# A change to a kernel

A Trainium2 kernel in raw Bass. Each change is traced through the code before it is run; then its result is given, and at the end why.

## The inputs

From the reference program:

~~~python
kernel_name = 'mk_macaron_d2_jaxref_r8_332c07'
~~~

The reference program's inputs, by name, type and shape:

~~~text
L0_attn_x: float32 [4, 1024, 128]
L0_attn_w_qkv: float32 [3072, 128]
L0_attn_w_out: float32 [128, 1024]
L0_attn_b_out: float32 [128]
L0_ffn_ln1_weight: float32 [128]
L0_ffn_ln1_bias: float32 [128]
L0_ffn_ln2_weight: float32 [128]
L0_ffn_ln2_bias: float32 [128]
L0_ffn_qkv_weight: float32 [192, 128]
L0_ffn_proj_weight: float32 [128, 128]
L0_ffn_router_weight: float32 [8, 128]
L0_ffn_moe_w1: float32 [8, 128, 256]
L0_ffn_moe_w2: float32 [8, 256, 128]
L1_attn_A: float32 [32, 32]
L1_attn_Bm: float32 [32, 128]
L1_attn_C: float32 [128, 32]
L1_attn_D: float32 [128, 128]
L1_attn_ln_w: float32 [128]
L1_attn_ln_b: float32 [128]
L1_attn_W1: float32 [512, 128]
L1_attn_b1: float32 [512]
L1_attn_W2: float32 [128, 512]
L1_attn_b2: float32 [128]
L1_ffn_w1: float32 [512, 128]
L1_ffn_b1: float32 [512]
L1_ffn_w2: float32 [128, 512]
L1_ffn_b2: float32 [128]
~~~

## The kernel

This version passes the check below. Parts that the changes do not touch are left out, as marked.

~~~python
import concourse.bass as bass
from concourse import mybir
from contextlib import ExitStack
F32 = mybir.dt.float32
F16 = mybir.dt.float16
U32 = mybir.dt.uint32
ALU = mybir.AluOpType
ACT = mybir.ActivationFunctionType
AX = mybir.AxisListType
NB, SEQ, D = 4, 1024, 128
GROUPS = SEQ // 128
EPS = 1e-5
MASKED = -1e30
ONE = 1
# ... lines 15 to 21 left out
FC = 4
STATE = 32
def causal_moe_ffn(nc, S, tag, s_weights, weights_loaded):
    x = S["x"]
    ident, lnw1, lnb1, lnw2, lnb2 = S["ident"], S["lnw1"], S["lnb1"], S["lnw2"], S["lnb2"]
    wqkv, wproj, wrouter, w1, w2 = S["wqkv"], S["wproj"], S["wrouter"], S["moe1"], S["moe2"]
    minus_half, epsilon, expert_ids = S["minus_half"], S["epsilon"], S["expert_ids"]
    with ExitStack() as ctx:
        def sb(name, shape, dt=F32):
            return ctx.enter_context(nc.sbuf_tensor(f"{tag}_{name}", shape, dt))
        def bank(name):
            return ctx.enter_context(nc.psum_tensor(f"{tag}_{name}", [128, 512], F32))
        sems = []
        def sem(name):
            sems.append(ctx.enter_context(nc.semaphore(f"{tag}_{name}")))
            return sems[-1]
        stats, mv = sb("stats", [128, NB, 6]), sb("mv", [128, NB, 2])
# ... lines 39 to 50 left out
        after = sb("after", [128, NB, D])
# ... lines 52 to 71 left out
        s_up, s_h, s_down, s_add = sem("up_done"), sem("h_done"), sem("down_done"), sem("add_done")
        first = [sum(NB - u for u in range(t)) for t in range(NB)]
        def grp(t, g):
            return t[:, bass.ds(g, 1), :, :].rearrange("p a s d -> p (a s) d")
        with nc.Block() as block:
# ... lines 77 to 81 left out
            def _(pool):
# ... lines 83 to 85 left out
                def a1(g):
                    pool.wait_ge(s_stats, ONE + g + 1)
                    pool.wait_ge(s_xn1, ONE + g)
                    var = mv[:, :, 1]
                    pool.tensor_tensor(roots[:, 0, :], var, epsilon[:, 0:NB], ALU.add)
# ... lines 91 to 96 left out
                    pool.tensor_scalar(roots[:, 2, :], roots[:, 0, :], EPS, None, ALU.add)
# ... lines 98 to 100 left out
                def a2(g):
                    pool.wait_ge(s_stats2, ONE + g + 1)
                    pool.wait_ge(s_xn2, ONE + g)
                    pool.tensor_tensor(roots2[:, 0, :], mv2[:, :, 1], epsilon[:, 0:NB], ALU.add)
# ... lines 105 to 117 left out
                with pool.Fori(0, GROUPS - 1) as g:
# ... lines 119 to 121 left out
                a2(GROUPS - 1)
            @block.scalar
            def _(act):
# ... lines 125 to 149 left out
                def gelu(g, c):
                    act.wait_ge(s_up, ONE + CHUNKS * g + c + 1)
                    act.wait_ge(s_down, ONE + EXPERTS * g + (max(c - H_RING, -2)) // 2 + 1)
                    nc.scalar.activation(hT[c % H_RING][:, :], up[c % UP_RING][:, :],
                                         ACT.Gelu_apprx_tanh).then_inc(s_h, 1)
# ... lines 155 to 176 left out
                with act.Fori(0, GROUPS // 2 - 1) as i:
                    group(2 * i, 0, True, True)
                    group(2 * i + 1, 1, True, True)
                group(GROUPS - 2, 0, False, True)
                group(GROUPS - 1, 1, False, False)
            @block.tensor
            def _(pe):
                def turn_tiles(src, signal, bank=turn):
                    for s in range(NB):
                        last = nc.tensor.transpose(bank[:, s * 128:(s + 1) * 128], src[:, s, :], ident[:, :])
# ... lines 187 to 217 left out
                def up_products(g, b, e):
                    for c in (2 * e, 2 * e + 1):
                        pe.wait_ge(s_h, ONE + CHUNKS * g + max(c - UP_RING + 1, 0))
                        nc.tensor.matmul(up[c % UP_RING][:, :], w1[:, c * 128:(c + 1) * 128], x2T[b][:, :],
                                         start=True, stop=True).then_inc(s_up, 1)
                def down_products(g, e):
                    pe.wait_ge(s_h, ONE + CHUNKS * g + 2 * e + 2)
# ... lines 225 to 257 left out
                with pe.Fori(0, GROUPS // 2 - 1) as i:
                    group(2 * i, 0, True, True)
                    group(2 * i + 1, 1, True, True)
                group(GROUPS - 2, 0, False, True)
                group(GROUPS - 1, 1, False, False)
            @block.vector
            def _(dve):
                def v_stats(g):
                    xg = grp(x, g)
                    for s in range(NB):
                        dve.bn_stats(stats[:, s, :], xg[:, s, :])
                    dve.drain()
                    for s in range(NB):
                        last = dve.bn_aggr(mv[:, s, :], stats[:, s, :])
                    last.then_inc(s_stats, 1)
                def v_norm1(g, b):
                    dve.wait_ge(s_root, ONE + g + 1)
                    dve.wait_ge(s_turn1, ONE + g)
                    xg = grp(x, g)
                    for s in range(NB):
                        dve.tensor_scalar(hs[b][:, s, :], xg[:, s, :], mv[:, s, 0:1], roots[:, 1, s:s + 1],
                                          ALU.subtract, ALU.mult)
                    for s in range(NB):
                        last = dve.tensor_scalar(xn1[:, s, :], xg[:, s, :], mv[:, s, 0:1], roots[:, 4, s:s + 1],
                                                 ALU.subtract, ALU.mult)
                    last.then_inc(s_xn1, 1)
                def v_scores(g):
                    dve.drain()
                    dve.wait_ge(s_pairs, ONE + g + 1)
                    for t in range(NB):
                        n = NB - t
                        dve.tensor_reduce(scores[:, t:NB, :, t],
                                          pairs[:, first[t]:first[t] + n, :].rearrange("p s (h d) -> p s h d", d=HD0),
                                          AX.X, ALU.add)
# ... lines 292 to 298 left out
                def v_values(g):
                    dve.wait_ge(s_exp, ONE + g + 1)
                    dve.wait_ge(s_turn2, ONE + g)
                    dve.tensor_reduce(small[:, 1, :, :], probs[:, :, :, :], AX.X, ALU.add)
# ... lines 303 to 311 left out
                def v_heads(g):
# ... lines 313 to 315 left out
                    for t in range(1, NB):
                        n = NB - t
                        dve.tensor_tensor(pvs[:, t:NB, :], pvs[:, t:NB, :], pvs[:, first[t]:first[t] + n, :], ALU.add)
# ... lines 319 to 323 left out
                def v_after(g, b):
                    dve.wait_ge(s_proj, ONE + g + 1)
                    dve.tensor_tensor(after[:, :, :], turn[:, :].rearrange("p (s d) -> p s d", d=D),
                                      hs[b][:, :, :], ALU.add)
# ... lines 328 to 349 left out
                def v_weights(g, b):
                    dve.wait_ge(s_gexp, ONE + g + 1)
                    dve.tensor_reduce(gsmall[:, 1, :], gate[:, :, :], AX.X, ALU.add)
# ... lines 353 to 373 left out
                    dve.tensor_tensor(weight[b][:, :, :], pick[:, :, 0, :], pick[:, :, 1, :], ALU.add)
                    dve.drain()
                def add_expert(g, b, e):
                    dve.wait_ge(s_down, ONE + EXPERTS * g + e + 1)
                    dve.wait_ge(s_add, ONE + EXPERTS * g + e)
                    xg = grp(x, g)
                    for s in range(NB):
                        last = dve.scalar_tensor_tensor(xg[:, s, :], down[e % 2][:, s * 128:(s + 1) * 128],
                                                        weight[b][:, s, e:e + 1], xg[:, s, :],
                                                        ALU.mult, ALU.add)
                    last.then_inc(s_add, 1)
                def residual(g):
                    xg = grp(x, g)
                    dve.scalar_tensor_tensor(xg, after[:, :, :], 0.5, xg, ALU.mult, ALU.add)
# ... lines 388 to 408 left out
                def group(g, b, front, back):
                    if front:
                        v_stats(g + 2)
# ... lines 412 to 416 left out
                v_stats(0)
# ... lines 418 to 421 left out
                v_stats(1)
                for e in range(EXPERTS):
                    between(-1, 1, e, True, True)
                with dve.Fori(0, GROUPS // 2 - 1) as i:
                    group(2 * i, 0, True, True)
                    group(2 * i + 1, 1, True, True)
                group(GROUPS - 2, 0, False, True)
                group(GROUPS - 1, 1, False, False)
def load_second_half(nc, ctx, A, S, load):
    load("bin1", [128, FC * D], A["bin1"])
    load("bin2", [128, FC * 128], A["bin2"])
    load("rnnA", [128, STATE], A["rnnA"])
    load("rnnB", [D, STATE], A["rnnB"])
    load("rnnC", [STATE, D], A["rnnC"])
    load("rnnD", [128, D], A["rnnD"])
    load("mlp1", [128, FC * 128], A["mlp1"])
    load("mlp2", [128, FC * D], A["mlp2"])
    load("chunk_bias", [128, 2 * FC], A["chunk_bias"])
    load("rows", [128, 4, D], A["rows"].partition_broadcast(128))
def layouts_second_half(f):
    import numpy as np
    chunks_first = lambda w: w.reshape(FC, 128, -1).transpose(1, 0, 2).reshape(128, -1)
    return {
        "bin1": chunks_first(f("L1_ffn_w1")), "bin2": f("L1_ffn_w2"),
        "rnnA": np.pad(f("L1_attn_A").T, ((0, 128 - STATE), (0, 0))), "rnnB": f("L1_attn_Bm").T, "rnnC": f("L1_attn_C").T,
        "rnnD": f("L1_attn_D").T,
        "mlp1": f("L1_attn_W1").T, "mlp2": chunks_first(f("L1_attn_W2").T),
        "chunk_bias": np.concatenate([f("L1_ffn_b1").reshape(FC, 128).T, f("L1_attn_b1").reshape(FC, 128).T], 1),
        "rows": np.stack([f("L1_attn_ln_w"), f("L1_attn_ln_b"), f("L1_attn_b2"), f("L1_ffn_b2")]),
    }
def binarize(nc, S):
    with ExitStack() as ctx:
        sgn = ctx.enter_context(nc.sbuf_tensor("sgn", [128, 2, FC, 128], F32))
        alpha = ctx.enter_context(nc.sbuf_tensor("alpha", [128, FC + 1], F32))
# ... lines 456 to 459 left out
        with nc.Block() as block:
# ... lines 461 to 465 left out
            def _(dve):
                dve.tensor_reduce(alpha[:, 0:FC], w1, AX.X, ALU.add, apply_absolute_value=True)
                dve.tensor_reduce(alpha[:, FC:FC + 1], w2, AX.XY, ALU.add, apply_absolute_value=True)
                dve.drain()
                dve.tensor_scalar(alpha[:, 0:FC], alpha[:, 0:FC], 1.0 / D, None, ALU.mult)
                dve.tensor_scalar(alpha[:, FC:FC + 1], alpha[:, FC:FC + 1], 1.0 / (FC * 128), None, ALU.mult)
                dve.drain()
                dve.wait_ge(s_sign, 2)
                for i, w in enumerate((w1, w2)):
                    for c in range(FC):
                        a = alpha[:, c:c + 1] if i == 0 else alpha[:, FC:FC + 1]
# ... lines 477 to 479 left out
                for i, w in enumerate((w1, w2)):
                    dve.tensor_tensor(sgn[:, i, :, :], sgn[:, i, :, :], w, ALU.add).then_inc(s_bin, 1)
                rows = S["rows"]
                dve.tensor_tensor(rows[:, 1, :], rows[:, 1, :], rows[:, 2, :], ALU.add)
# ... lines 484 to 488 left out
            def _(pe):
                for i in range(2):
                    pe.wait_ge(s_bin, i + 1)
                    for c in range(FC):
                        last = nc.tensor.transpose(banks[i][:, c * 128:(c + 1) * 128], sgn[:, i, c, :],
                                                   S["ident"][:, :])
                    last.then_inc(s_turn, 1)
def second_half(nc, S, out, s_store, tag):
    x = S["x"]
    ident, rows, bias = S["ident"], S["rows"], S["chunk_bias"]
    rnnA, rnnB, rnnC, rnnD = S["rnnA"], S["rnnB"], S["rnnC"], S["rnnD"]
    minus_half = S["minus_half"]
    with ExitStack() as ctx:
        def sb(name, shape, dt=F32):
            return ctx.enter_context(nc.sbuf_tensor(f"{tag}_{name}", shape, dt))
        def bank(name):
            return ctx.enter_context(nc.psum_tensor(f"{tag}_{name}", [128, 512], F32))
        sems = []
        def sem(name):
            sems.append(ctx.enter_context(nc.semaphore(f"{tag}_{name}")))
            return sems[-1]
        NORMS = ("a", "p", "r", "z")
        FFNS = ("a", "r", "z")
        stats = {k: sb(f"stats_{k}", [128, NB, 6]) for k in NORMS}
        mv = {k: sb(f"mv_{k}", [128, NB, 2]) for k in NORMS}
        root = {k: sb(f"root_{k}", [128, 2, NB]) for k in NORMS}
        xn = {k: [sb(f"xn_{k}", [128, NB, D])] * 2 for k in ("a", "r", "z")}
        xn["p"] = [sb(f"xn_p{i}", [128, NB, D]) for i in range(2)]
        nT = {k: [sb(f"nT_{k}", [128, 512])] * 2 for k in ("a", "r", "z")}
        nT["p"] = [sb(f"nT_p{i}", [128, 512]) for i in range(2)]
        state = [sb(f"state{i}", [128, 512]) for i in range(2)]
        mixed = sb("mixed", [128, NB, D])
        resid = sb("resid", [128, NB, D])
        h_pre = [sb(f"h_pre{c}", [128, 512]) for c in range(FC)]
        h_post = [sb(f"h_post{c}", [128, 512]) for c in range(FC)]
        H = {"a": h_pre, "r": h_post, "z": h_post}
        scan = [bank(f"scan{i}") for i in range(2)]
        pre_misc, post_misc = bank("pre_misc"), bank("post_misc")
        up_pre, up_post = [bank(f"up_pre{i}") for i in range(2)], [bank(f"up_post{i}") for i in range(2)]
        MISC = {"a": pre_misc, "p": pre_misc, "r": post_misc, "z": post_misc}
        UP = {"a": up_pre, "r": up_post, "z": up_post + up_pre}
        W1 = {"a": S["bin1"], "r": S["mlp1"], "z": S["bin1"]}
        W2 = {"a": S["bin2"], "r": S["mlp2"], "z": S["bin2"]}
        BIAS = {"a": 0, "r": FC, "z": 0}
        s_stats = {k: sem(f"stats_{k}") for k in NORMS}
        s_root = {k: sem(f"root_{k}") for k in NORMS}
        s_xn = {k: sem(f"xn_{k}") for k in NORMS}
        s_turn = {k: sem(f"turned_{k}") for k in NORMS}
        s_nT = {k: sem(f"nT_{k}") for k in NORMS}
        s_up = {k: sem(f"up_{k}") for k in FFNS}
        s_h = {k: sem(f"h_{k}") for k in FFNS}
        s_down = {k: sem(f"down_{k}") for k in FFNS}
# ... lines 541 to 547 stand in the diff
                for s in sems:
                    sp.sem_inc(s, ONE)
                for g in range(GROUPS):
                    sp.wait_ge(s_x["z"], ONE + g + 1)
                    sp.dma_start(out[:, 128 * g:128 * (g + 1), :].rearrange("s p d -> p s d"),
                                 x[:, g, :, :]).then_inc(s_store, 16)
                sp.wait_ge(s_store, 16 * GROUPS)
# ... lines 555 to 608 stand in the diff
                                             rows[:, 3, :].unsqueeze(1).broadcast_to([128, NB, D]), ALU.mult, ALU.add)
# ... lines 610 to 621 stand in the diff
                    dve.tensor_tensor(resid[:, :, :], y[:, :, :],
                                      rows[:, 0, :].unsqueeze(1).broadcast_to([128, NB, D]), ALU.mult)
                    dve.drain()
                    dve.tensor_tensor(resid[:, :, :], resid[:, :, :],
                                      rows[:, 1, :].unsqueeze(1).broadcast_to([128, NB, D]), ALU.add)
                    dve.drain()
                    dve.tensor_tensor(grp(g), grp(g), resid[:, :, :], ALU.add)
                    dve.drain()
                def v_update_mlp(g):
                    dve.wait_ge(s_down["r"], ONE + g + 1)
# ... lines 632 to 740 stand in the diff
                def run(plan, t):
# ... lines 742 to 768 stand in the diff
                    if s == 0:
                        act.wait_ge(s_up[k], ONE + FC * g + c + 1)
                        if k == "z":
                            act.wait_ge(s_down["r"], ONE + g + 1)
                        else:
                            act.wait_ge(s_down["z" if k == "r" else "a"], ONE + g)
                    ins = nc.scalar.activation(H[k][c][:, s * 128:(s + 1) * 128],
                                               UP[k][c % len(UP[k])][:, s * 128:(s + 1) * 128], ACT.Gelu,
# ... lines 777 to 815 stand in the diff
HH = HEADS // 2
FINE = SEQ // BLK
NBLK = [FINE // 2 ** (l + 1) for l in range(1, LEVELS + 1)]
BASE = [FINE + sum(NBLK[:l]) for l in range(LEVELS)]
QBLK = 96
assert BASE[-1] + NBLK[-1] == QBLK - 1
COLS = [SEQ // 2 ** l for l in range(LEVELS + 1)]
COL0 = [sum(COLS[:l]) for l in range(LEVELS + 1)]
X_UP, M_UP, A_UP, N_UP, Y_UP, DEN_UP = 16.0, 16.0, 256.0, 256.0, 64.0, 64.0
ATT_EPS = 1e-8
MASK0 = -3e38
LEAST = 1e-20
LOW = 32
def attention_layouts(f):
    import numpy as np
    w = f("L0_attn_w_qkv").reshape(3, HEADS, HD, D).transpose(0, 2, 1, 3).reshape(3, HD, HEADS * D)
# ... lines 832 to 865 left out
def hierarchical_attention(nc, S, att):
    x, ident = S["x"], S["ident"]
    sel = S["att_sel"][:, :].rearrange("p (j h) -> p j h", h=HEADS)
    selT = S["att_selT"][:, :].rearrange("h (j p) -> h j p", p=128)
    with ExitStack() as ctx:
        sb = lambda n, shape, dt=F32: ctx.enter_context(nc.sbuf_tensor("at_" + n, shape, dt))
        bank = lambda n: ctx.enter_context(nc.psum_tensor("at_" + n, [128, 512], F32))
        sems = []
        def sem(n):
            sems.append(ctx.enter_context(nc.semaphore("at_" + n)))
            return sems[-1]
        stats, mv, root = sb("stats", [128, GROUPS, 6]), sb("mv", [128, GROUPS, 2]), sb("root", [128, 3, GROUPS])
        xn = sb("xn", [128, GROUPS, D])
# ... lines 879 to 896 left out
        den = xn[0:HEADS, :, :].rearrange("h g d -> h (g d)")
# ... lines 898 to 907 left out
        s_stats, s_root, s_xn = sem("stats"), sem("root"), sem("xn")
# ... lines 909 to 914 left out
        s_ahi, s_a4, s_y, s_yhi, s_ylo, s_out, s_x = (sem("a_hi"), sem("a4"), sem("y"), sem("y_hi"), sem("y_lo"),
# ... lines 916 to 918 left out
        s_mm, s_peak, s_allpeak, s_up, s_hi, s_lo = (ctx.enter_context(nc.semaphore("at_" + n)) for n in
# ... lines 920 to 946 left out
        def xs(s):
            return x[:, :, bass.ds(s, 1), :].rearrange("p g a d -> p g (a d)")
        def weight_use(u):
            c, r = divmod(u, 4)
            half, part = divmod(r, 2)
            return A_ORDER[c], half, 16 * A_ORDER[c] + 8 * part
        with nc.Block() as block:
# ... lines 954 to 958 left out
            def _(pool):
                def scales(s):
                    pool.wait_ge(s_stats, ONE + s + 1)
                    pool.wait_ge(s_xn, ONE + s)
                    pool.tensor_tensor(root[:, 0, :], mv[:, :, 1], S["epsilon"][:, 0:GROUPS], ALU.add)
                    pool.drain()
                    pool.tensor_tensor(root[:, 1, :], root[:, 0, :], S["minus_half"][:, 0:GROUPS], ALU.pow)
                    pool.drain()
                    pool.tensor_scalar(root[:, 2, :], root[:, 1, :], X_UP, None, ALU.mult).then_inc(s_root, 1)
                def pool_levels(s):
                    pool.wait_ge(s_xT, ONE + s + 1)
                    for l in range(1, LEVELS + 1):
                        v = xT[:, COL0[l - 1]:COL0[l - 1] + COLS[l - 1]].rearrange("p (t o) -> p t o", o=2)
                        last = pool.tensor_tensor(xT[:, COL0[l]:COL0[l] + COLS[l]], v[:, :, 0], v[:, :, 1], ALU.add)
# ... lines 973 to 975 left out
                    pool.tensor_tensor(xs(s), xs(s), S["att_bias"][:, :, :].broadcast_to([128, GROUPS, D]),
                                       ALU.add).then_inc(s_bias, 1)
                def all_peaks(i):
                    pool.wait_ge(s_peak, i + 1)
                    pool.partition_all_reduce(allpeak[:, 16 * i:16 * i + 16], peak[:, 16 * i:16 * i + 16], 128,
                                              bass.bass_isa.ReduceOp.max).then_inc(s_allpeak, 1)
# ... lines 982 to 985 left out
                with pool.Fori(0, NB - 1) as s:
# ... lines 987 to 989 left out
            def _(act):
# ... lines 991 to 1040 left out
                def hi_den(s):
                    act.wait_ge(s_dall, ONE + s + 1)
                    for src, q, up in den_parts():
                        nc.scalar.activation(den_hi[:, :, q].rearrange("h i q -> h q i"), src, ACT.Copy,
# ... lines 1045 to 1108 left out
                with act.Fori(0, NB - 1) as s:
# ... lines 1110 to 1112 left out
            def _(pe):
# ... lines 1114 to 1117 left out
                def rows(s, u):
# ... lines 1119 to 1121 left out
                    for j in range(4):
                        last = nc.tensor.transpose(b[:, 128 * j:128 * (j + 1)], xn[:, 4 * u + j, :], ident[:, :])
                    last.then_inc(s_tr, 1)
                def turn_values(s, u):
# ... lines 1126 to 1128 left out
                    for j in range(8):
                        src = keys[:, 16 * u + 2 * j:16 * u + 2 * j + 2, :, :].rearrange("p q e i -> p (q e i)")
                        last = nc.tensor.transpose(b[:, 128 * j:128 * (j + 1)], src, ident16[:, :])
                    last.then_inc(s_tr, 1)
                def xm(s, c, h):
                    src = lambda lo: keys[:, 32 * c:32 * c + 32, 2 * lo, :] if c < 2 else coarse_q[:, lo, :, :]
# ... lines 1135 to 1140 left out
                    for i, (w, lo) in enumerate((("Mhi", 0), ("Mhi", 1), ("Mlo", 0))):
                        last = nc.tensor.matmul(ring[n % RING][:, :], att[w][:, h * D:(h + 1) * D], src(lo),
                                                start=(i == 0), stop=(i == 2))
                    last.then_inc(s_xm, 1)
                def logits_of(s, blk):
# ... lines 1146 to 1149 left out
                    if q == 0:
                        pe.wait_ge(s_sread, ONE + 6 * s + max(k - 1, 0))
                        if k < 2:
                            pe.wait_ge(s_x, ONE + 8 * s)
# ... lines 1154 to 1163 left out
                def denominators(s, coarse):
                    pe.wait_ge(s_sums, ONE + 2 * s + coarse + 1)
                    q, n = (FINE, QBLK - FINE) if coarse else (0, FINE)
                    for i in range(BLK):
                        b, at = divmod(n * i, 512)
                        for m, (half, lo) in enumerate(((0, 0), (0, 1), (1, 0), (1, 1))):
                            last = nc.tensor.matmul(ring[2 * coarse + b][0:HEADS, at:at + n], sel[:, BLK * half + i, :],
# ... lines 1171 to 1193 left out
                def apply_weights(s, ck, half):
# ... lines 1195 to 1203 left out
                    for l in range(1, LEVELS + 1):
# ... lines 1205 to 1207 left out
                        if blk % 2 == 1:
                            cnt = (64 * (ck + 1) - start + step - 1) // step
                            jobs.append((BASE[l - 1] + blk // 2, i, cnt, start - 64 * ck, step))
                    for a, (q, i, cnt, at, step) in enumerate(jobs):
                        rhs = A4T[:, half, q // 2, :].rearrange("p (h i) -> p h i", i=BLK)[:, :, i:i + cnt]
                        last = nc.tensor.matmul(y[:, :, at:at + (cnt - 1) * step + 1:step], values[:, q // 2, q % 2, :], rhs,
                                                start=(a == 0), stop=(a == len(jobs) - 1), skip_group_check=True)
                    last.then_inc(s_y, 1)
                def project(s, t):
                    pe.wait_ge(s_ylo, ONE + 32 * s + 4 * (t + 1))
                    pe.wait_ge(s_x, ONE + 8 * s + max(t - 1, 0))
# ... lines 1219 to 1262 left out
                with pe.Fori(0, NB - 1) as s:
# ... lines 1264 to 1266 left out
            def _(dve):
                def statistics(s):
                    for g in range(GROUPS):
                        dve.bn_stats(stats[:, g, :], xs(s)[:, g, :])
                    dve.drain()
                    for g in range(GROUPS):
                        last = dve.bn_aggr(mv[:, g, :], stats[:, g, :])
# ... lines 1274 to 1305 left out
                def shift(s, k):
# ... lines 1307 to 1310 left out
                    src = sbk[j][:, :].rearrange("p (q i) -> p q i", i=BLK)
                    if k < 4:
                        dve.tensor_tensor(t, src, S["att_mask"][:, :].unsqueeze(1).broadcast_to([128, 32, BLK]),
                                          ALU.add).then_inc(s_sread, 1)
                        dve.drain()
                        src = t
# ... lines 1317 to 1336 left out
                def all_levels(s):
                    dv = den[:, :].rearrange("h (q i) -> h i q", i=BLK)
                    for k in range(2):
                        dve.wait_ge(s_den, ONE + 3 * s + k + 1)
                        b = ring[k][0:HEADS, :].rearrange("h (i q) -> h i q", q=FINE)
                        dve.tensor_scalar(dv[:, 8 * k:8 * k + 8, :], b, ATT_EPS, None, ALU.add).then_inc(s_denread, 1)
                    dve.drain()
                    dve.wait_ge(s_cden, ONE + s + 1)
                    for l in range(1, LEVELS + 1):
                        n, b = NBLK[l - 1], BASE[l - 1] - FINE
                        at = spots(den, l)
# ... lines 1348 to 1408 left out
                def update(s, t):
                    dve.wait_ge(s_out, ONE + 8 * s + t + 1)
                    xt = xs(s)[:, t, :]
                    dve.scalar_tensor_tensor(xt, sbk[t % 2][:, 0:D], att["undo"][:, 2:3], xt, ALU.mult,
                                             ALU.add).then_inc(s_x, 1)
# ... lines 1414 to 1477 left out
                def factors(i, k):
                    part = slice(16 * i, 16 * i + 16)
# ... lines 1480 to 1521 left out
def macaron_kernel(nc, A, out, phases):
    with ExitStack() as ctx:
        def sb(name, shape, dt=F32):
            return ctx.enter_context(nc.sbuf_tensor(name, shape, dt))
        S = {"x": sb("x_all", [128, GROUPS, NB, D])}
        first, experts, others = [], [], []
        def load(name, shape, src, dt=F32, into=others):
# ... lines 1529 to 1550 left out
        with nc.Block() as block:
            @block.sync
            def _(sp):
                for s in range(NB):
                    sp.dma_start(S["x"][:, :, s, :], A["x"][s].rearrange("(g p) d -> p g d", p=128)).then_inc(s_first, 16)
                for loads, signal in ((first, s_first), (experts, s_experts), (others, s_others)):
                    for dst, src in loads:
                        sp.dma_start(dst[tuple(slice(None) for _ in dst.shape)], src).then_inc(signal, 16)
# ... lines 1559 to 1624 left out
~~~

## The check

Each version is built for the chip and then run in the instruction-level simulator with its race detector on. The run must end, and the outputs must be finite and agree with the reference within bounds. A version can fail by a data race, a semaphore race, a deadlock, NaN or inf, wrong values, a read of memory that it has not written, or a refusal by the build. The simulator fills memory that was never written with NaN and refuses most reads of bytes that still belong to an earlier tile.

## Change 1, to the kernel above

~~~diff
--- before.py
+++ after.py
@@ -541,7 +541,7 @@
         s_x = {k: sem(f"x_{k}") for k in FFNS}
         s_step, s_tanh, s_out, s_zero = sem("step_product"), sem("tanh_done"), sem("mixed_product"), sem("zero_state")
         def grp(g):
-            return x[:, bass.ds(g, 1), :, :].rearrange("p a s d -> p (a s) d")
+            return x[:, g, :, :]
         with nc.Block() as block:
             @block.sync
             def _(sp):
@@ -555,54 +555,52 @@
             @block.gpsimd
             def _(pool):
                 def rsqrt(k, g):
+                    if not 0 <= g < GROUPS:
+                        return
                     pool.wait_ge(s_stats[k], ONE + g + 1)
                     pool.wait_ge(s_xn[k], ONE + g)
                     pool.tensor_tensor(root[k][:, 0, :], mv[k][:, :, 1], S["epsilon"][:, 0:NB], ALU.add)
                     pool.drain()
                     pool.tensor_tensor(root[k][:, 1, :], root[k][:, 0, :], minus_half[:, 0:NB],
                                        ALU.pow).then_inc(s_root[k], 1)
-                def body(g, post, pre):
-                    if pre:
-                        rsqrt("a", g + 1)
-                    if post:
-                        rsqrt("r", g - 1)
-                        rsqrt("z", g - 1)
-                    if pre:
-                        rsqrt("p", g + 1)
-                body(-1, False, True)
-                body(0, False, True)
-                with pool.Fori(1, GROUPS - 1) as g:
-                    body(g, True, True)
-                body(GROUPS - 1, True, False)
-                body(GROUPS, True, False)
+                rsqrt("a", 0)
+                rsqrt("a", 1)
+                rsqrt("p", 0)
+                rsqrt("a", 2)
+                rsqrt("p", 1)
+                for g in range(GROUPS + 1):
+                    rsqrt("r", g - 1)
+                    rsqrt("a", g + 3)
+                    rsqrt("z", g - 1)
+                    rsqrt("p", g + 2)
             @block.vector
             def _(dve):
-                def v_stats(k, src):
+                def v_stats(k, g, src):
                     for s in range(NB):
                         dve.bn_stats(stats[k][:, s, :], src[:, s, :])
                     dve.drain()
                     for s in range(NB):
                         last = dve.bn_aggr(mv[k][:, s, :], stats[k][:, s, :])
                     last.then_inc(s_stats[k], 1)
-                def v_norm(k, g, b, src):
+                def v_norm(k, g, src):
                     dve.wait_ge(s_root[k], ONE + g + 1)
                     dve.wait_ge(s_turn[k], ONE + g)
                     for s in range(NB):
-                        last = dve.tensor_scalar(xn[k][b][:, s, :], src[:, s, :], mv[k][:, s, 0:1],
+                        last = dve.tensor_scalar(xn[k][g % 2][:, s, :], src[:, s, :], mv[k][:, s, 0:1],
                                                  root[k][:, 1, s:s + 1], ALU.subtract, ALU.mult)
                     last.then_inc(s_xn[k], 1)
-                def v_nT(k, g, b):
+                def v_nT(k, g):
                     dve.wait_ge(s_turn[k], ONE + g + 1)
                     if k == "p":
-                        dve.tensor_copy(nT[k][b][:, :].rearrange("p (t s) -> p s t", s=NB),
+                        dve.tensor_copy(nT[k][g % 2][:, :].rearrange("p (t s) -> p s t", s=NB),
                                         MISC[k][:, :].rearrange("p (s t) -> p s t", s=NB)).then_inc(s_nT[k], 1)
                         return
                     dve.wait_ge(s_up[k], ONE + FC * g)
                     if k == "r":
-                        dve.tensor_scalar(nT[k][b][:, :], MISC[k][:, :], S["lnw_rnn"], S["lnb_rnn"],
+                        dve.tensor_scalar(nT[k][g % 2][:, :], MISC[k][:, :], S["lnw_rnn"], S["lnb_rnn"],
                                           ALU.mult, ALU.add).then_inc(s_nT[k], 1)
                     else:
-                        dve.tensor_copy(nT[k][b][:, :], MISC[k][:, :]).then_inc(s_nT[k], 1)
+                        dve.tensor_copy(nT[k][g % 2][:, :], MISC[k][:, :]).then_inc(s_nT[k], 1)
                 def v_update_bin(k, g):
                     dve.wait_ge(s_down[k], ONE + g + 1)
                     dve.scalar_tensor_tensor(resid[:, :, :], MISC[k][:, :].rearrange("p (s d) -> p s d", d=D), 0.5,
@@ -610,12 +608,12 @@
                     dve.drain()
                     dve.tensor_tensor(grp(g), grp(g), resid[:, :, :], ALU.add).then_inc(s_x[k], 1)
                     dve.drain()
-                def v_mix(g, b):
+                def v_mix(g):
                     dve.wait_ge(s_out, ONE + g + 1)
                     dve.tensor_tensor(mixed[:, :, :], post_misc[:, :].rearrange("p (s d) -> p s d", d=D),
-                                      xn["p"][b][:, :, :], ALU.add)
-                    dve.drain()
-                    v_stats("r", mixed)
+                                      xn["p"][g % 2][:, :, :], ALU.add)
+                    dve.drain()
+                    v_stats("r", g, mixed)
                 def v_resid(g):
                     y = xn["r"][0]
                     dve.drain()
@@ -632,109 +630,139 @@
                     dve.tensor_tensor(grp(g), post_misc[:, :].rearrange("p (s d) -> p s d", d=D), grp(g),
                                       ALU.add).then_inc(s_x["r"], 1)
                     dve.drain()
-                def pre_first(g, b):
-                    v_stats("a", grp(g))
-                    v_norm("a", g, b, grp(g))
-                def body(g, b, post, pre):
-                    if pre:
-                        pre_first(g + 1, 1 - b)
-                        v_nT("a", g + 1, 1 - b)
+                def body(g):
+                    post, p_next, a_next, a_ahead = g >= 1, g + 1 < GROUPS, g + 2 < GROUPS, g + 3 < GROUPS
+                    if a_next:
+                        v_nT("a", g + 2)
                     if post:
-                        v_mix(g - 1, 1 - b)
-                        v_norm("r", g - 1, 1 - b, mixed)
-                        v_nT("r", g - 1, 1 - b)
+                        v_mix(g - 1)
+                    if p_next:
+                        v_norm("p", g + 1, grp(g + 1))
+                    if post:
+                        v_norm("r", g - 1, mixed)
+                    if p_next:
+                        v_nT("p", g + 1)
+                    if post:
+                        v_nT("r", g - 1)
+                    if a_ahead:
+                        v_stats("a", g + 3, grp(g + 3))
+                    if post:
                         v_resid(g - 1)
+                    if a_ahead:
+                        v_norm("a", g + 3, grp(g + 3))
                     if post:
                         v_update_mlp(g - 1)
-                        v_stats("z", grp(g - 1))
-                        v_norm("z", g - 1, 1 - b, grp(g - 1))
-                        v_nT("z", g - 1, 1 - b)
-                    if pre:
-                        v_update_bin("a", g + 1)
-                        v_stats("p", grp(g + 1))
-                        v_norm("p", g + 1, 1 - b, grp(g + 1))
-                        v_nT("p", g + 1, 1 - b)
+                        v_stats("z", g - 1, grp(g - 1))
+                        v_norm("z", g - 1, grp(g - 1))
+                        v_nT("z", g - 1)
+                    if a_next:
+                        v_update_bin("a", g + 2)
+                        v_stats("p", g + 2, grp(g + 2))
                     if post:
                         v_update_bin("z", g - 1)
                 for half in state:
                     last = dve.memset(half[:, :], 0.0)
                 last.then_inc(s_zero, 1)
-                body(-1, 1, False, True)
-                body(0, 0, False, True)
-                with dve.Fori(0, GROUPS // 2 - 1) as i:
-                    body(2 * i + 1, 1, True, True)
-                    body(2 * i + 2, 0, True, True)
-                body(GROUPS - 1, 1, True, False)
-                body(GROUPS, 0, True, False)
-            def up_piece(pe, k, g, b, i, last_z=None, groups_a=None):
+                for g in range(2):
+                    v_stats("a", g, grp(g))
+                    v_norm("a", g, grp(g))
+                    v_nT("a", g)
+                v_update_bin("a", 0)
+                v_stats("p", 0, grp(0))
+                v_norm("p", 0, grp(0))
+                v_nT("p", 0)
+                v_stats("a", 2, grp(2))
+                v_norm("a", 2, grp(2))
+                v_update_bin("a", 1)
+                v_stats("p", 1, grp(1))
+                for g in range(GROUPS + 1):
+                    body(g)
+            def up_piece(pe, k, g, i):
                 c, s = divmod(i, NB)
                 if s == 0:
                     pe.wait_ge(s_nT[k], ONE + g + 1)
                     if k == "a" and c < 2:
-                        if last_z is not None:
-                            pe.wait_ge(s_h["z"], ONE + FC * last_z)
+                        pe.wait_ge(s_h["z"], ONE + FC * max(g - 3, 0))
+                        pe.wait_ge(s_h["a"], ONE + FC * g - (2 - c if g else 0))
                     elif k == "r" and c < 2:
                         pe.wait_ge(s_h["z"], ONE + FC * g)
                     elif k == "z" and c < 2:
                         pe.wait_ge(s_h["r"], ONE + FC * (g + 1))
                     elif k == "z":
-                        pe.wait_ge(s_h["a"], ONE + FC * groups_a)
+                        pe.wait_ge(s_h["a"], ONE + FC * min(g + 4, GROUPS))
                     else:
                         pe.wait_ge(s_h[k], ONE + FC * g + c - 1)
                 ins = nc.tensor.matmul(UP[k][c % len(UP[k])][:, s * 128:(s + 1) * 128], W1[k][:, c * 128:(c + 1) * 128],
-                                       nT[k][b][:, s * 128:(s + 1) * 128], start=True, stop=True)
+                                       nT[k][g % 2][:, s * 128:(s + 1) * 128], start=True, stop=True)
                 if s == NB - 1:
                     ins.then_inc(s_up[k], 1)
             def down_piece(pe, k, g, i):
                 s, c = divmod(i, FC)
                 if i == 0:
                     pe.wait_ge(s_h[k], ONE + FC * (g + 1))
+                    if k == "a":
+                        pe.wait_ge(s_nT["p"], ONE + g)
                 ins = nc.tensor.matmul(MISC[k][:, s * 128:(s + 1) * 128], H[k][c][:, s * 128:(s + 1) * 128],
                                        W2[k][:, c * 128:(c + 1) * 128], start=(c == 0), stop=(c == FC - 1))
                 if i == NB * FC - 1:
                     ins.then_inc(s_down[k], 1)
-            def turn_piece(pe, k, g, b, s):
+            def turn_piece(pe, k, g, s):
                 if s == 0:
                     pe.wait_ge(s_xn[k], ONE + g + 1)
                     if k == "a":
-                        pe.wait_ge(s_nT["p"], ONE + g)
-                ins = nc.tensor.transpose(MISC[k][:, s * 128:(s + 1) * 128], xn[k][b][:, s, :], ident[:, :])
+                        pe.wait_ge(s_x["a"], ONE + (g if g >= 2 else 0))
+                    if k == "p":
+                        pe.wait_ge(s_nT["a"], ONE + min(g + 2, GROUPS))
+                        pe.wait_ge(s_x["a"], ONE + g + 1)
+                ins = nc.tensor.transpose(MISC[k][:, s * 128:(s + 1) * 128], xn[k][g % 2][:, s, :], ident[:, :])
                 if s == NB - 1:
                     ins.then_inc(s_turn[k], 1)
-            def input_piece(pe, g, b, s):
+            def input_piece(pe, g, s):
                 if s == 0:
                     pe.wait_ge(s_nT["p"], ONE + g + 1)
                 part = slice(128 * s, 128 * (s + 1))
-                nc.tensor.matmul(scan[b][0:STATE, part], rnnB[:, :], nT["p"][b][:, part], start=(s == 0), stop=False,
-                                 skip_group_check=True)
-            def mix_piece(pe, g, b, i):
+                nc.tensor.matmul(scan[g % 2][0:STATE, part], rnnB[:, :], nT["p"][g % 2][:, part], start=(s == 0),
+                                 stop=False, skip_group_check=True)
+            def mix_piece(pe, g, i):
                 s, second = divmod(i, 2)
                 if i == 0:
                     pe.wait_ge(s_tanh, ONE + 128 * (g + 1))
                     pe.wait_ge(s_x["z"], ONE + g)
-                lhs = (nT["p"][b][:, :] if second else state[b][0:STATE, :]).rearrange("p (t s) -> p s t", s=NB)[:, s, :]
-                ins = nc.tensor.matmul(post_misc[:, s * 128:(s + 1) * 128], lhs, (rnnD if second else rnnC)[:, :],
+                lhs = (nT["p"][g % 2][:, :] if second else state[g % 2][0:STATE, :])
+                ins = nc.tensor.matmul(post_misc[:, s * 128:(s + 1) * 128],
+                                       lhs.rearrange("p (t s) -> p s t", s=NB)[:, s, :],
+                                       (rnnD if second else rnnC)[:, :],
                                        start=not second, stop=bool(second))
                 if i == 2 * NB - 1:
                     ins.then_inc(s_out, 1)
-            UP_A = [6, 7, 8, 9, 18, 19, 22, 23]
-            UP_R = [16, 17, 20, 21, 24, 25, 26, 27]
-            DOWN_A = [38, 39, 40, 41, 42, 43, 44, 45]
-            def plan_post(pe, g, b, groups_a):
-                p = [(2 + i // 2, mix_piece, (pe, g, b, i)) for i in range(2 * NB)]
-                p += [(12 + s // 2, turn_piece, (pe, "r", g, b, s)) for s in range(NB)]
-                p += [(UP_R[i // 2], up_piece, (pe, "r", g, b, i)) for i in range(16)]
-                p += [(30 + i // 2, down_piece, (pe, "r", g, i)) for i in range(16)]
-                p += [(46 + s // 2, turn_piece, (pe, "z", g, b, s)) for s in range(NB)]
-                p += [(50 + i // 2, up_piece, (pe, "z", g, b, i, None, groups_a)) for i in range(16)]
-                p += [((60 if i < 4 else 62) + i // 2, down_piece, (pe, "z", g, i)) for i in range(16)]
-                return p
-            def plan_pre(pe, g, b, last_z):
-                p = [(s // 2, turn_piece, (pe, "a", g, b, s)) for s in range(NB)]
-                p += [(UP_A[i // 2], up_piece, (pe, "a", g, b, i, last_z)) for i in range(16)]
-                p += [(DOWN_A[i // 2], down_piece, (pe, "a", g, i)) for i in range(16)]
-                p += [(62 + s // 2, turn_piece, (pe, "p", g, b, s)) for s in range(NB)]
-                p += [(70 + s // 2, input_piece, (pe, g, b, s)) for s in range(NB)]
+            SLOTS = {
+                "turn_a": [0, 1, 2, 3], "mix": list(range(4, 12)),
+                "up_a": list(range(12, 22)) + [50, 51, 52, 53, 54, 55],
+                "turn_p": [22, 23, 24, 25], "turn_r": [26, 27, 28, 29], "input": [30, 31, 32, 33],
+                "up_r": list(range(34, 50)), "down_r": list(range(56, 72)),
+                "down_a": list(range(72, 84)) + [88, 89, 106, 107], "turn_z": [84, 85, 86, 87],
+                "up_z": list(range(90, 106)), "down_z": list(range(110, 126)),
+            }
+            BURST = 1
+            GELU_A, GELU_R, GELU_Z = [16, 20, 54, 58], [38, 42, 46, 50], [94, 98, 102, 106]
+            def plan_of(pe, g):
+                p = []
+                at = lambda k, i: SLOTS[k][i]
+                if g + 2 < GROUPS:
+                    p += [(at("turn_a", s), turn_piece, (pe, "a", g + 2, s)) for s in range(NB)]
+                    p += [(at("up_a", i), up_piece, (pe, "a", g + 2, i)) for i in range(16)]
+                    p += [(at("down_a", i), down_piece, (pe, "a", g + 2, i)) for i in range(16)]
+                if g + 1 < GROUPS:
+                    p += [(at("turn_p", s), turn_piece, (pe, "p", g + 1, s)) for s in range(NB)]
+                    p += [(at("input", s), input_piece, (pe, g + 1, s)) for s in range(NB)]
+                if g >= 1:
+                    p += [(0 if g == BURST else at("mix", i), mix_piece, (pe, g - 1, i)) for i in range(2 * NB)]
+                    p += [(at("turn_r", s), turn_piece, (pe, "r", g - 1, s)) for s in range(NB)]
+                    p += [(at("up_r", i), up_piece, (pe, "r", g - 1, i)) for i in range(16)]
+                    p += [(at("down_r", i), down_piece, (pe, "r", g - 1, i)) for i in range(16)]
+                    p += [(at("turn_z", s), turn_piece, (pe, "z", g - 1, s)) for s in range(NB)]
+                    p += [(at("up_z", i), up_piece, (pe, "z", g - 1, i)) for i in range(16)]
+                    p += [(at("down_z", i), down_piece, (pe, "z", g - 1, i)) for i in range(16)]
                 return p
             @block.tensor
             def _(pe):
@@ -742,27 +770,34 @@
                     for at, f, args in plan:
                         if at == t:
                             f(*args)
-                def body(g, b, post, pre):
-                    plan = plan_post(pe, g - 1, 1 - b, g + 2 if pre else GROUPS) if post else []
-                    plan += plan_pre(pe, g + 1, 1 - b, g - 1 if post else None) if pre else []
+                def body(g):
+                    b = g % 2
+                    plan = plan_of(pe, g)
                     for t in range(128):
                         last = state[b][:, NB * (t - 1):NB * t] if t else state[1 - b][:, 512 - NB:512]
                         pe.wait_ge(s_tanh, ONE + 128 * g + t)
                         nc.tensor.matmul(scan[b][0:STATE, NB * t:NB * (t + 1)], rnnA[:, :], last, start=False,
                                          stop=(t == 127), skip_group_check=True).then_inc(s_step, 1)
                         run(plan, t)
-                pre = plan_pre(pe, 0, 0, None)
+                def pieces(f, n, *args):
+                    for i in range(n):
+                        f(pe, *args, i)
+                pieces(turn_piece, NB, "a", 0)
+                pieces(up_piece, 16, "a", 0)
+                pe.wait_ge(s_nT["a"], ONE + 1)
+                pieces(turn_piece, NB, "a", 1)
+                pe.wait_ge(s_nT["a"], ONE + 2)
+                pieces(down_piece, 16, "a", 0)
+                pieces(up_piece, 16, "a", 1)
+                pieces(turn_piece, NB, "p", 0)
+                pieces(input_piece, NB, 0)
+                pieces(down_piece, 16, "a", 1)
+                pe.wait_ge(s_zero, ONE + 1)
+                for g in range(GROUPS):
+                    body(g)
+                plan = plan_of(pe, GROUPS)
                 for t in range(128):
-                    run(pre, t)
-                pe.wait_ge(s_zero, ONE + 1)
-                body(0, 0, False, True)
-                with pe.Fori(0, GROUPS // 2 - 1) as i:
-                    body(2 * i + 1, 1, True, True)
-                    body(2 * i + 2, 0, True, True)
-                body(GROUPS - 1, 1, True, False)
-                post = plan_post(pe, GROUPS - 1, 1, GROUPS)
-                for t in range(128):
-                    run(post, t)
+                    run(plan, t)
             @block.scalar
             def _(act):
                 def gelu_piece(k, g, c, s):
@@ -777,39 +812,37 @@
                                                bias=bias[:, BIAS[k] + c:BIAS[k] + c + 1])
                     if s == NB - 1:
                         ins.then_inc(s_h[k], 1)
-                GELU_A, GELU_R = [8, 10, 20, 24], [18, 22, 26, 28]
-                def plan_gelus(g_post, g_pre):
+                def plan_gelus(g):
                     p = []
                     for c in range(FC):
                         for s in range(NB):
-                            if g_post is not None:
-                                p.append((GELU_R[c] + s // 2, ("r", g_post, c, s)))
-                                p.append((52 + 2 * c + s // 2, ("z", g_post, c, s)))
-                            if g_pre is not None:
-                                p.append((GELU_A[c] + s // 2, ("a", g_pre, c, s)))
+                            if g >= 1:
+                                p.append((GELU_R[c] + s, ("r", g - 1, c, s)))
+                                p.append((GELU_Z[c] + s, ("z", g - 1, c, s)))
+                            if g + 2 < GROUPS:
+                                p.append((GELU_A[c] + s, ("a", g + 2, c, s)))
                     return p
                 def run(plan, t):
                     for at, args in plan:
                         if at == t:
                             gelu_piece(*args)
-                def body(g, b, post, pre):
-                    plan = plan_gelus(g - 1 if post else None, g + 1 if pre else None)
-                    if post:
+                def body(g):
+                    b = g % 2
+                    plan = plan_gelus(g)
+                    if g >= 2:
                         act.wait_ge(s_out, ONE + g - 1)
                     for t in range(128):
                         act.wait_ge(s_step, ONE + 128 * g + t + 1)
                         nc.scalar.activation(state[b][0:STATE, NB * t:NB * (t + 1)], scan[b][0:STATE, NB * t:NB * (t + 1)],
                                              ACT.Tanh).then_inc(s_tanh, 1)
                         run(plan, t)
-                plan = plan_gelus(None, 0)
-                for t in range(128):
-                    run(plan, t)
-                body(0, 0, False, True)
-                with act.Fori(0, GROUPS // 2 - 1) as i:
-                    body(2 * i + 1, 1, True, True)
-                    body(2 * i + 2, 0, True, True)
-                body(GROUPS - 1, 1, True, False)
-                plan = plan_gelus(GROUPS - 1, None)
+                for g in range(2):
+                    for c in range(FC):
+                        for s in range(NB):
+                            gelu_piece("a", g, c, s)
+                for g in range(GROUPS):
+                    body(g)
+                plan = plan_gelus(GROUPS)
                 for t in range(128):
                     run(plan, t)
 HEADS, HD, BLK, LEVELS = 16, 64, 16, 5
~~~

### Trace

1. The diff, in order.
- `grp(g)` becomes `x[:, g, :, :]`; `g` is now always a Python integer.
- gpsimd: `rsqrt` skips groups out of range; the order becomes a0, a1, p0, a2, p1, then per body r(g-1), a(g+3), z(g-1), p(g+2). It touches `root` and `mv`.
- vector: `b` becomes `g % 2`; the body is reordered so that "a" runs two to three groups ahead and "p" one to two ahead. It touches `xn`, `nT`, `mixed`, `resid` and `x`.
- tensor: new waits in `up_piece`, `down_piece` and `turn_piece`; a `SLOTS` table; a prologue; unrolled bodies. It touches `scan`, `pre_misc`, `post_misc`, `up_pre` and `up_post`.
- scalar: new gelu slots, prologue gelus for groups 0 and 1, and a wait on `s_out` only for g >= 2.

2. Names and shapes. `up_a` has 10+6=16 slots, `down_a` 12+4=16, and the other up and down lists 16 each. `pieces(input_piece, NB, 0)` calls `f(pe, 0, i)`, which matches `input_piece(pe, g, s)`; the calls of `turn_piece`, `up_piece` and `mix_piece` also match. `x[:, g, :, :]` is the form already in the store. No buffer is added.

3. Does the pool order match the vector order? The vector prologue takes statistics a0, a1, p0, a2, p1, and each body r(g-1), a(g+3), z(g-1), p(g+2). The two sequences are equal. Last trips: body 4 makes a7, body 5 makes p7 and body 8 makes r7 and z7. Each `rsqrt` waits for `s_xn[k] >= ONE + g`, so `root` is not rewritten before its norm has read it.

4. Prologue by hand. PE: turn a0, up a0, wait nT a 1, turn a1, wait nT a 2, down a0, up a1, turn p0, input 0, down a1. Vector: nT a1 needs `s_up["a"] >= ONE + 4`, met by up a0, whose pieces 2 and 3 need only gelus 0 and 1. `v_update_bin("a", 0)` needs down a0; p0 follows; norm a2 needs two turns of "a"; update a1 needs down a1, which needs nT p0. Gelu a1 needs `s_down["a"] >= ONE + 1`. The chain runs through.

5. `pre_misc`, body g. Order: turn a(g+2), turn p(g+1), down a(g+2).
- Turn a(g+2) waits `s_x["a"] >= ONE + g + 2`, so update a(g+1) has read the bank.
- Turn p(g+1) waits `s_nT["a"] >= ONE + min(g+3, 8)`, so nT a(g+2) has read it; in body 6 its `s_x["a"] >= ONE + 8` covers down a7.
- Down a(g+2) waits `s_nT["p"] >= ONE + g + 2`.
- In the prologue, down a0 waits only `s_nT["p"] >= ONE`, but `pe.wait_ge(s_nT["a"], ONE + 2)` stands before it.

Every reuse has a wait for its reader.

6. `up_pre`. Suspicion: up a(g), c=0 waits `s_h["a"] >= ONE + FC*g - 2`. Bank 0 was last read by gelu 2 of group g-1, which brings the count to FC*g-1, so this wait is one short; c=1 is one short likewise. PE has, however, already passed `down_piece` of "a" g-1, with `pe.wait_ge(s_h[k], ONE + FC * (g + 1))`, which is FC*g for that group. In the prologue down a0 precedes up a1; in body g, down a(g+1) belongs to body g-1. The earlier down wait supplies the missing count.

7. "z" also uses `up_pre` for c=2 and 3. Up a in body B has group B+2 and waits for FC*(B-1) z gelus, covering z groups 0 to B-2, the last one issued. Up z in body B, c=2, waits `s_h["a"] >= ONE + FC*min(B+3, 8)`, covering a(B+2). In body 8 the previous z readers are covered by down z6's wait on `s_h["z"]`. Both directions are ordered.

8. `post_misc` and `up_post`. Mix(g-1) waits for update z(g-2). Turn r follows norm r, which follows `v_mix`. Down r follows the r gelus, hence nT r. Turn z follows norm z, after `v_update_mlp`. Down z follows nT z through the gelus. Up r waits for all earlier z gelus, and up z for all r gelus.

9. Two-deep "p" buffers. In body g, norm p(g+1) writes `xn["p"][(g+1)%2]`, the buffer of p(g-1). Its reader `v_mix(g-1)` is earlier on the same queue, with `dve.drain()` after the read, and turns through p(g) are waited for. `nT["p"]` of g+1 overwrites that of g-1, last read by mix(g-1); `v_mix` waited `s_out >= ONE + g`. The Trainium skill's tensor engine page says matmuls complete in program order, so the input pieces are finished too.

10. `scan` and `state`. Input(g+1) at slots 30 to 33 starts a group in `scan[(g+1)%2]`, last read by tanh of g-1; the step at t=0 waited `s_tanh >= ONE + 128*g`. The running steps use the other bank, so the start bit, which by the PSUM page clears a whole bank in the written quadrants, does not touch them. Tanh of g overwrites the state of g-2; the `s_out >= ONE + g - 1` wait covers mix(g-2). For g=0 and 1 no older mix exists, and the zeroing is ordered by `s_zero` before the first step.

11. Can PE, scalar and vector block in a ring? Up a c=0 occupies slots 12-15, gelu 16-19; c=1 16-19, gelu 20-23; c=2 begins at 20 and needs gelu 0, ended at 19; it ends at 51 before gelu 54. For r, c=2 at 42 needs the gelu ending at 41. For z, c=2 at 98 needs a gelus ended at 61. Downs at 56, 72 and 110 follow gelus ending at 53, 61 and 109. A slot's piece follows its own step, so every dependence points to an earlier slot or body.
Vector order against PE: nT a (slot 3), mix (11), norm p before turn p (22), norm r before turn r (26), nT p (25) before input (30), nT r (29) before up r (34), update mlp (71), norm z before turn z (84), update a (107), update z (125). Norm a(g+3) needs only turn a(g+2). In body 1 all mix pieces move to slot 0, after tanh 128. No ring forms; body 8 has the same order without steps.

12. Values. x(g+1) is unchanged between stats p in body g-1 and norm p in body g. Resid, mlp and z updates of g-1 keep their order, and the drains in `v_resid` and the updates remain. `resid` is shared, but each use ends with a drain. The a updates touch other groups.

13. Forecast. The riskiest access is up a's first two chunks into `up_pre`, whose own wait is one count short; the earlier `down_piece` wait on `s_h["a"]` closes it. The "p" buffer reuse closes by `v_mix`. No failure is found in the printed lines, so a pass is expected.

Verdict before the run: it passes the check (chance of passing: 88 in 100).

### Result

The version passed the check.

## Why change 1 passed

A near version failed with a data race:

~~~text
PsumBankConflict: PSUM bank conflict (core 0): DVE READ(r_pre_misc) and the earlier PE WRITE(r_pre_misc) both use PSUM bank 2, partitions 0-31, and nothing orders them: the earlier instruction is PE instruction #8346 and engine DVE is only synchronized with PE instructions through #8344.
Prior Instruction I-11394 :  PE Matmult wait:S[r_x_a]>=2 out=[dt.float32@r_pre_misc_set:[[512, 128], [1, 128]]] in=[dt.float32@ident_set:[[128, 128], [1, 128]], dt.float32@r_xn_a_set:[[512, 128], [1, 128]]] start_tensor_calc=True stop_tensor_calc=True is_transpose=True tile_size=(128, 128) tile_position=(0, 0) 
[cut]
~~~

From that version to this one:

~~~diff
--- before.py
+++ after.py
@@ -683,5 +683,5 @@
                     pe.wait_ge(s_nT[k], ONE + g + 1)
                     if k == "a" and c < 2:
-                        pe.wait_ge(s_h["z"], ONE + FC * max(g - 2, 0))
+                        pe.wait_ge(s_h["z"], ONE + FC * max(g - 3, 0))
                         pe.wait_ge(s_h["a"], ONE + FC * g - (2 - c if g else 0))
                     elif k == "r" and c < 2:
@@ -702,5 +702,5 @@
                     pe.wait_ge(s_h[k], ONE + FC * (g + 1))
                     if k == "a":
-                        pe.wait_ge(s_nT["p"], ONE + max(g - 1, 0))
+                        pe.wait_ge(s_nT["p"], ONE + g)
                 ins = nc.tensor.matmul(MISC[k][:, s * 128:(s + 1) * 128], H[k][c][:, s * 128:(s + 1) * 128],
                                        W2[k][:, c * 128:(c + 1) * 128], start=(c == 0), stop=(c == FC - 1))
@@ -711,5 +711,5 @@
                     pe.wait_ge(s_xn[k], ONE + g + 1)
                     if k == "a":
-                        pe.wait_ge(s_x["a"], ONE + max(g - 1, 0))
+                        pe.wait_ge(s_x["a"], ONE + (g if g >= 2 else 0))
                     if k == "p":
                         pe.wait_ge(s_nT["a"], ONE + min(g + 2, GROUPS))
~~~

The easiest place to break is the start of body 0, where PE turns group 2 into `pre_misc` while the bank may still hold the down product of group 1, awaiting `v_update_bin("a", 1)`. The guarding line is `pe.wait_ge(s_x["a"], ONE + (g if g >= 2 else 0))`: for g=2 it waits for 3, the starting ONE plus the updates of groups 0 and 1.

The near version had `ONE + max(g - 1, 0)`, which is 2 for g=2 and so asks only for the update of group 0. Its message prints that wait, `S[r_x_a]>=2`, on a transpose from `r_xn_a` into `r_pre_misc`. The unordered DVE READ is likely `v_update_bin("a", 1)`; the message does not name the instruction.

In general, turn a(g+2) in body g now waits ONE + g + 2, so update a(g+1) has finished. Groups 0 and 1 keep the value ONE because their order differs: turn a1 comes before down a0 on PE, and `pe.wait_ge(s_nT["a"], ONE + 1)` covers its reuse of the bank.

The deciding rule is in the message and on the PSUM page: a PE write and a DVE read of one bank and quadrant must be ordered. On a chip the near version could collide (not run).

The trace in hindsight. The forecast was right. Step 5 decided it: "Turn a(g+2) waits `s_x["a"] >= ONE + g + 2`, so update a(g+1) has read the bank" is exactly the order that the near version lacked, its count being one lower. Step 13 calls up a's first chunks the riskiest access, whereas the near run broke at turn a. The shortfall in step 6 recounts: bank 0's last reader brings the count to FC*g-1 and the wait asks FC*g-2, with `down_piece` having already waited for FC*g. The pass agrees with that closing and with the absence of a ring in step 11.

To carry over. When a pipelined PSUM bank is given a new order of uses, take each PE write to the bank, name the last engine read before it, and check that the awaited count includes that very read, at the first trip after the prologue as well as in a middle trip.
